# A change to a kernel

A Trainium2 kernel in Tile for eight cores. Each change is traced through the code before it is run; then its result is given, and at the end why.

## The inputs

From the reference program:

~~~python
kernel_name = 'mk_audio_tower_d1_tok_audfeat256_r4_027551'
~~~

The reference program's inputs, by name, type and shape, before any split over the cores:

~~~text
x: bfloat16 [128, 375, 64]
L0_tok_A_log: bfloat16 [3, 64, 64]
L0_tok_D: bfloat16 [3, 64]
L0_tok_W_dbc: bfloat16 [3, 129, 64]
L0_tok_W_dt: bfloat16 [3, 64, 1]
L0_tok_b_dt: bfloat16 [3, 64]
L0_attn_Lambda_re: bfloat16 [64]
L0_attn_Lambda_im: bfloat16 [64]
L0_attn_B: bfloat16 [64, 64, 2]
L0_attn_C: bfloat16 [64, 64, 2]
L0_attn_D: bfloat16 [64]
L0_attn_log_step: bfloat16 [64, 1]
L0_ffn_router_w: bfloat16 [32, 64]
L0_ffn_router_b: bfloat16 [32]
L0_ffn_W1: bfloat16 [32, 64, 16]
L0_ffn_b1: bfloat16 [32, 16]
L0_ffn_W2: bfloat16 [32, 16, 64]
L0_ffn_b2: bfloat16 [32, 64]
~~~

## The kernel

This version passes the check below.

~~~python
import ml_dtypes
import numpy as np
from concourse import mybir
BF = mybir.dt.bfloat16
F32 = mybir.dt.float32
F16 = mybir.dt.float16
I32 = mybir.dt.int32
ALU = mybir.AluOpType
ACT = mybir.ActivationFunctionType
AX = mybir.AxisListType
STEPS = (372, 186, 93)
UB = (16, 8, 8)
NU = (3, 2, 2)
NS = (4, 2, 2)
GATE = 60
MB = (7, 5, 5)
PRE = (1, 1, 1)
CAPS = {"misc": 2, "u": 2, "y": 1, "H": 5}
PIECES = ((0, 8), (8, 11), (11, 12))
TWO_PI = 6.2831850
def input_shard_spec():
    return {"x": (("core_a", "core_b", "hbm"), None, None)}
def _consts():
    p = np.arange(128)
    t8, bp = (p // 8) % 8, p % 8
    cols = {}
    cols["ident"] = np.eye(128)
    cols["i2"] = (p[:, None] % 64 == np.arange(64)[None]).astype(float)
    cols["m8t"] = (t8[:, None] == np.arange(8)[None]).astype(float)
    cols["m8"] = (bp[:, None] == np.arange(8)[None]).astype(float)
    h = p // 64
    c = np.arange(64)
    ct, cb, ch = c // 16, (c // 2) % 8, c % 2
    cols["spair"] = 0.5 * ((t8[:, None] // 2 == ct) & (bp[:, None] == cb) & (h[:, None] == ch))
    c = np.arange(128)
    ct, cb, ch = c // 16, (c // 2) % 8, c % 2
    cols["sfull"] = 1.0 * ((t8[:, None] == ct) & (bp[:, None] == cb) & (h[:, None] == ch))
    cols["ones"] = np.ones((128, 128))
    c = np.arange(512)
    cols["ec"] = np.where(p[:, None] == c[None] // 16, -1e30, 0.0)
    cols["nio"] = np.broadcast_to(32.0 - np.arange(32)[None], (128, 32))
    cols["tt"] = np.broadcast_to(np.arange(96.0)[None], (128, 96))
    off, arrs, o = {}, [], 0
    for k, v in cols.items():
        off[k] = (o, v.shape[1])
        o += v.shape[1]
        arrs.append(v.astype(np.float32))
    return off, np.ascontiguousarray(np.concatenate(arrs, 1)).astype(ml_dtypes.bfloat16)
def kernel(tc, ins, outs):
    nc = tc.nc
    with tc.sbuf_pool(name="cst", bufs=1) as cst, tc.psum_pool(
        name="ps", bufs=1
    ) as ps:
        _body(tc, nc, ins, outs, cst, ps)
def _body(tc, nc, ins, outs, cst, ps):
    V, S, G, T = nc.vector, nc.scalar, nc.gpsimd, nc.tensor
    off, carr = _consts()
    x = ins["x"]
    ct = cst.tile([128, carr.shape[1]], BF, name="ct")
    cd = nc.inline_tensor(carr)
    def K(name, rows=128):
        o, n = off[name]
        return ct[0:rows, o : o + n]
    NXT = 47
    xr = cst.tile([128, NXT, 64], BF, name="xr")
    V.memset(xr[:, NXT - 1, :], 0.0)
    def load_x(eng, k):
        for h in range(2):
            eng.dma_start(
                out=xr[64 * h : 64 * h + 64, k, :],
                in_=x[8 * h : 8 * h + 8, 8 * k : 8 * k + 8, :].rearrange("b t e -> t b e"),
            )
    def load_x_rest(k0):
        xv = x[:, 0:368, :].rearrange("b (k t) e -> b t k e", t=8)
        for i in range(8):
            for h in range(2):
                nc.sync.dma_start(
                    out=xr[64 * h + 8 * i : 64 * h + 8 * i + 8, k0:46, :],
                    in_=xv[8 * h : 8 * h + 8, i, k0:46, :],
                )
        for h in range(2):
            nc.sync.dma_start(
                out=xr[64 * h : 64 * h + 32, 46, :],
                in_=x[8 * h : 8 * h + 8, 368:372, :].rearrange("b t e -> t b e"),
            )
    pre0 = S.preload_act_table_set("natural_log_exp_and_others")
    al = cst.tile([128, 3, 64], BF, name="al")
    wr = cst.tile([128, 3, 64], BF, name="wr")
    wd = cst.tile([1, 3, 64], BF, name="wd")
    wt = cst.tile([1, 3, 64], BF, name="wt")
    bd = cst.tile([128, 3], BF, name="bd")
    brow = cst.tile([128, 3, 64], BF, name="brow")
    V.memset(brow[:], 0.0)
    for h in range(2):
        nc.sync.dma_start(out=al[64 * h : 64 * h + 64, :, :], in_=ins["L0_tok_A_log"][:, :, :].rearrange("l e n -> e l n"))
    G.dma_start(out=ct[:], in_=cd[:, :])
    load_x(nc.sync, 0)
    load_x(nc.sync, 1)
    nc.sync.dma_start(out=wr[:], in_=ins["L0_tok_W_dbc"][:, 1:129, :].rearrange("l c e -> c l e"))
    G.dma_start(out=wd[:], in_=ins["L0_tok_W_dbc"][:, 0:1, :].rearrange("l c e -> c l e"))
    G.dma_start(out=wt[:], in_=ins["L0_tok_W_dt"][:, :, :].rearrange("l e c -> c l e"))
    for h in range(2):
        G.dma_start(out=brow[64 * h : 64 * h + 1, :, :], in_=ins["L0_tok_b_dt"][:, :].unsqueeze(0))
        nc.sync.dma_start(out=bd[64 * h : 64 * h + 64, :].unsqueeze(2), in_=ins["L0_tok_D"][:, :].rearrange("l e -> e l").unsqueeze(2))
    for k in range(2, 6):
        load_x(nc.sync, k)
    load_x_rest(6)
    prm = cst.tile([128, 3], BF, name="prm")
    for h in range(2):
        for i, nm in enumerate(("L0_attn_Lambda_re", "L0_attn_Lambda_im")):
            nc.sync.dma_start(out=prm[64 * h : 64 * h + 64, i : i + 1], in_=ins[nm][:].unsqueeze(1))
        nc.sync.dma_start(out=prm[64 * h : 64 * h + 64, 2:3], in_=ins["L0_attn_log_step"][:, :])
    bt = cst.tile([64, 64, 2], BF, name="bt")
    cc = cst.tile([64, 64, 2], BF, name="cc")
    dd = cst.tile([64, 1], BF, name="dd")
    rw = cst.tile([32, 64], BF, name="rw")
    w1 = cst.tile([65, 512], BF, name="w1")
    w2 = cst.tile([128, 4, 64], BF, name="w2")
    b2w = cst.tile([32, 64], BF, name="b2w")
    rwt = cst.tile([65, 32], BF, name="rwt")
    nc.sync.dma_start(out=bt[:], in_=ins["L0_attn_B"][:, :, :])
    nc.sync.dma_start(out=cc[:], in_=ins["L0_attn_C"][:, :, :])
    nc.sync.dma_start(out=dd[:], in_=ins["L0_attn_D"][:].unsqueeze(1))
    nc.sync.dma_start(out=rw[:], in_=ins["L0_ffn_router_w"][:, :])
    nc.sync.dma_start(out=rwt[64:65, :], in_=ins["L0_ffn_router_b"][:].unsqueeze(0))
    nc.sync.dma_start(out=w1[0:64, :].rearrange("d (e h) -> d e h", h=16), in_=ins["L0_ffn_W1"][:, :, :].rearrange("e d h -> d e h"))
    nc.sync.dma_start(out=w1[64:65, :], in_=ins["L0_ffn_b1"][:, :].flatten().unsqueeze(0))
    nc.sync.dma_start(out=w2[:], in_=ins["L0_ffn_W2"][:, :, :].flatten_outer_dims().rearrange("(c p) d -> p c d", p=128))
    nc.sync.dma_start(out=b2w[:], in_=ins["L0_ffn_b2"][:, :])
    ident = K("ident")
    i2 = K("i2")
    def bank(i):
        return ps.tile([128, 512], F32, name=f"bank{i}")
    sc = cst.tile([128, 16], F32, name="sc")
    ang = cst.tile([128, 2, 96], F32, name="ang")
    angi = cst.tile([128, 2, 96], I32, name="angi")
    trig = cst.tile([128, 2, 96], F32, name="trig")
    cosT, sinT = trig[:, 0, :], trig[:, 1, :]
    ob = cst.tile([128, 12, 64], BF, name="ob")
    gat = [nc.dram_tensor(f"gat{i}", [128, 512 * (k1 - k0)], BF) for i, (k0, k1) in enumerate(PIECES[:-1])]
    gat.append(cst.tile([128, 64 * (STEPS[2] - 8 * PIECES[-1][0])], BF, name="gat"))
    with tc.issue_after(pre0.ins):
        with tc.sbuf_pool(name="wk", bufs=2) as wk, tc.sbuf_pool(name="mp", bufs=1) as mp:
            _main(**{k: v for k, v in locals().items()})
def _main(tc, nc, ins, outs, mp, wk, ps, V, S, G, T, K, xr, al, wr, wd, wt, bd, brow, prm, ang, angi, bt, cc, dd, rw, w1, w2, b2w, rwt,
          ident, i2, bank, sc, trig, NXT, ob, gat, **_):
    lre, lim, dl, r_, thn = (sc[:, i : i + 1] for i in range(5))
    cosT, sinT = trig[:, 0, :], trig[:, 1, :]
    bdf = mp.tile([128, 3], F32, name="bdf")
    G.tensor_copy(out=bdf[:], in_=bd[:])
    abf = mp.tile([128, 3, 64], BF, name="abf")
    HS = (slice(0, 64), slice(64, 128))
    S.activation(out=abf[:].rearrange("p l n -> p (l n)"), in_=al[:].rearrange("p l n -> p (l n)"), func=ACT.Exp)
    W = []
    def wu_piece(eng, wu, l, e0, e1):
        eng.tensor_tensor(
            out=wu[:, e0:e1, :],
            in0=abf[:, l, :].unsqueeze(1).to_broadcast([128, e1 - e0, 64]),
            in1=i2[:, e0:e1].unsqueeze(2).to_broadcast([128, e1 - e0, 64]),
            op=ALU.mult,
        )
    for l in range(3):
        wu = mp.tile([128, 64, 64], BF, name=f"wu{l}")
        wall = mp.tile([128, 192], BF, name=f"wall{l}")
        dup = mp.tile([128, 128], BF, name=f"dup{l}")
        p = bank(l)
        for hs in HS:
            T.matmul(p[hs, 0:64], lhsT=wd[:, l, :], rhs=wt[:, l, :], start=True, stop=True)
        for hs in HS:
            T.matmul(p[hs, 64:192], lhsT=wr[:, l, :], rhs=ident, start=True, stop=True)
        V.tensor_copy(out=wall[:], in_=p[:, 0:192])
        V.tensor_scalar(
            out=dup[:].rearrange("p (b e) -> p b e", b=2), in0=i2.unsqueeze(1).to_broadcast([128, 2, 64]),
            scalar1=bdf[:, l : l + 1], scalar2=0.5 if l < 2 else 1.0, op0=ALU.mult, op1=ALU.mult,
        )
        if l == 0:
            wu_piece(V, wu, 0, 0, 40)
            wu_piece(G, wu, 0, 40, 64)
        W.append((wu, wall[:, 0:64], wall[:, 64:192], dup))
    xT = [None] + [mp.tile([128, n * 64], BF, name=f"xT{l}") for l, n in ((1, 24), (2, 12))]
    x0t = {}
    for l, n in ((1, 186), (2, 93)):
        V.memset(xT[l][:, 8 * n :], 0.0)
    ct2 = [[mp.tile([128, 8, 8, 2], BF, name=f"ct2{l}_{i}") for i in range(NS[l])] for l in range(3)]
    xd = [[mp.tile([128, 8, 8, 2], BF, name=f"xd{l}_{i}") for i in range(NS[l])] for l in range(3)]
    for l in range(3):
        for tl in ct2[l] + xd[l]:
            V.memset(tl[:], 0.0)
    nblk = [(s + 7) // 8 for s in STEPS]
    sch = Sched()
    add = sch.add
    E = mybir.EngineType
    groups = [((0, 256), (256, 512)), ((0, 512),), ((0, 512),)]
    blk = [[dict() for _ in range(n)] for n in nblk]
    mt = [dict(), dict(), dict()]
    xav = [dict(), dict(), dict()]
    stepop = [dict(), dict(), dict()]
    brel = [dict(), dict(), dict()]
    aops = [dict(), dict(), dict()]
    ublk = [[dict() for _ in range((s + UB[l] - 1) // UB[l])] for l, s in enumerate(STEPS)]
    def xload(k0):
        ks = range(k0, min(k0 + 2, NXT))
        n = 64 * len(ks)
        st = {}
        def pe():
            st["p"] = bank(sch.bank)
            for i, k in enumerate(ks):
                for hs in HS:
                    T.matmul(st["p"][hs, 64 * i : 64 * i + 64], lhsT=xr[hs, k, :], rhs=i2[hs, :], start=True, stop=True)
        def ev():
            x0t[k0 // 2] = xt = wk.tile([128, 128], BF, name="xT0", bufs=4)
            if n < 128:
                V.memset(xt[:, n:], 0.0)
            S.activation(out=xt[:, 0:n], in_=st["p"][:, 0:n], func=ACT.Copy)
        vt = 8 * k0 - 40
        war = [brel[0][k0 - 7]] if k0 >= 8 else []
        o = add("PM", 66, war, pe, vt, acquire="misc", ni=8)
        o = add("A", 158, [o], ev, vt, release="misc")
        for k in ks:
            xav[0][k] = [o]
    def ufront(l, kb):
        wu, w2b, wbc, dup = W[l]
        ub = UB[l]
        N = 8 * ub
        sc_ = 2**l
        vt = sc_ * ub * kb - 14
        xv = lambda: x0t[kb][:] if l == 0 else xT[l][:, N * kb : N * kb + N]
        B = ublk[l][kb]
        subs = [k for k in range(kb * ub // 8, (kb + 1) * ub // 8) if k < nblk[l]]
        war = []
        if kb >= NU[l]:
            war = [stepop[l][ub * (kb - NU[l] + 1) - 2]]
        if kb >= 2:
            war.append(aops[l][kb - 2])
        xdep = [o for k in subs for o in xav[l][k]]
        def pe1():
            p = B["p"] = bank(sch.bank)
            for i, hs in enumerate(HS):
                T.matmul(p[hs, 0:N], lhsT=w2b[hs], rhs=xv()[hs], start=True, stop=False, skip_group_check=True)
            for hs in HS:
                T.matmul(p[hs, 0:N], lhsT=brow[hs, l, :], rhs=K("ones")[hs, 0:N], start=False, stop=True, skip_group_check=True)
        def abs_():
            B["sp"] = wk.tile([128, 128], F32, name="sp", bufs=3)
            S.activation(out=B["sp"][:, 0:N], in_=B["p"][:, 0:N], func=ACT.Abs)
        def exp_():
            S.activation(out=B["sp"][:, 0:N], in_=B["sp"][:, 0:N], func=ACT.Exp, scale=-1.0)
        def ln_():
            S.activation(out=B["sp"][:, 0:N], in_=B["sp"][:, 0:N], func=ACT.Ln, bias=1.0)
        def dT_():
            B["dT"] = wk.tile([128, N], BF, name=f"dT{l}")
            V.scalar_tensor_tensor(out=B["dT"][:], in0=B["p"][:, 0:N], scalar=0.0, in1=B["sp"][:, 0:N], op0=ALU.max, op1=ALU.add)
        def dxT_():
            B["dxT"] = wk.tile([128, N], BF, name=f"dxT{l}")
            G.tensor_mul(out=B["dxT"][:], in0=B["dT"][:], in1=xv())
        def swap_():
            B["pu"] = bank(sch.bank)
            for i, hs in enumerate(HS):
                T.matmul(B["pu"][HS[1 - i], 0:N], lhsT=i2[hs, :], rhs=B["dT"][hs], start=True, stop=True)
        def dTs_():
            B["dTs"] = wk.tile([128, N], BF, name=f"dTs{l}")
            S.activation(out=B["dTs"][:], in_=B["pu"][:, 0:N], func=ACT.Copy)
        o1 = add("PM", N * 1.03, xdep + war, pe1, vt, acquire="misc", ni=8)
        oa = add("A", 51 + N * 0.834, [o1], abs_, vt)
        oe = add("A", 94 + N * 0.834, [oa], exp_, vt)
        ol = add("A", 94 + N * 0.834, [oe], ln_, vt)
        od = add("V", 68 + N * 1.04, [ol], dT_, vt - 20, release="misc")
        B["dxT_op"] = add("G", 135 + N * 2, [od], dxT_, vt - 20)
        os_ = add("PS", N * 0.52, [od], swap_, vt, acquire="u", ni=4)
        ots = add("A", 51 + N * 0.834, [os_], dTs_, vt, release="u")
        for k in subs:
            sfront(l, k)
        ne = 512 // N
        ng = 64 // ne
        last = None
        for g in range(ng):
            def u1(lo, g=g):
                if lo == 0:
                    B[f"u{g}"] = bank(sch.bank)
                    if g == 0:
                        B["a"] = wk.tile([128, N, 64], F16, name=f"a{l}", bufs=NU[l])
                for i in range(lo, lo + ne // 2):
                    for j, hs in enumerate(HS):
                        T.matmul(B[f"u{g}"][HS[1 - j], N * i : N * i + N], lhsT=wu[hs, ne * g + i, :], rhs=B["dTs"][hs], start=True, stop=True)
            def ex(g=g):
                S.activation(
                    out=B["a"][:, :, ne * g : ne * g + ne].rearrange("p c e -> p e c"),
                    in_=B[f"u{g}"][:].rearrange("p (e c) -> p e c", e=ne),
                    func=ACT.Exp,
                    scale=-1.0,
                )
            v = vt + sc_ * g / 2
            o = add("PS", 133, [ots] + wuop[l] + ([last] if last else []), lambda f=u1: f(0), v, acquire="u", ni=2 * ne)
            o = add("PS", 133, [o], lambda f=u1: f(ne // 2), v, ni=2 * ne)
            last = o
            ox_ = add("A", 478, [o], ex, v, release="u")
        aops[l][kb] = ox_
    def sfront(l, k):
        wu, w2b, wbc, dup = W[l]
        sc_ = 2**l
        vt = sc_ * 8 * k - 12
        xv = lambda: x0t[k // 2][:, 64 * (k % 2) : 64 * (k % 2) + 64] if l == 0 else xT[l][:, 64 * k : 64 * k + 64]
        B = blk[l][k]
        kb, r = divmod(k, UB[l] // 8)
        U = ublk[l][kb]
        ns = NS[l]
        war = [stepop[l][8 * (k - ns + 1) - 1], brel[l][k - ns]] if k >= ns else []
        c2 = B["c2"] = ct2[l][k % ns]
        def pe2():
            p = B["p"] = bank(sch.bank)
            for hs in HS:
                T.matmul(p[hs, 64:192], lhsT=xv()[hs], rhs=wbc[hs, :], start=True, stop=True)
            for hs in HS:
                T.matmul(p[hs, 192:256], lhsT=U["dxT"][hs, 64 * r : 64 * r + 64], rhs=i2[hs, :], start=True, stop=True)
            for hs in HS:
                T.matmul(p[hs, 0:64], lhsT=wbc[hs, 64:128], rhs=xv()[hs], start=True, stop=True)
        def rw_():
            B["rw"] = wk.tile([128, 3, 64], BF, name=f"rw{l}", bufs=ns)
            S.activation(out=B["rw"][:].rearrange("p a e -> p (a e)"), in_=B["p"][:, 64:256], func=ACT.Copy)
        def c2_():
            for h, hs in enumerate(HS):
                S.activation(
                    out=c2[hs, :, :, h],
                    in_=B["p"][hs, 0:64].rearrange("p (t b) -> p t b", b=8),
                    func=ACT.Copy,
                    scale=0.5 if l < 2 else 1.0,
                )
        def cb_():
            junk = wk.tile([128, 64], BF, name="junk")
            B["cb"] = wk.tile([128, 1], F32, name=f"cb{l}")
            V.scalar_tensor_tensor(
                out=junk[:], in0=B["rw"][:, 0, :], scalar=1.0, in1=B["rw"][:, 1, :], op0=ALU.mult, op1=ALU.mult, accum_out=B["cb"][:]
            )
        def Bd_():
            B["Bd"] = wk.tile([128, 8, 64], BF, name=f"Bd{l}", bufs=ns)
            G.tensor_mul(
                out=B["Bd"][:],
                in0=B["rw"][:, 0:1, :].to_broadcast([128, 8, 64]),
                in1=K("m8t").unsqueeze(2).to_broadcast([128, 8, 64]),
            )
        def dxd_():
            B["dxd"] = wk.tile([128, 8, 64], BF, name=f"dxd{l}", bufs=ns)
            G.tensor_mul(
                out=B["dxd"][:],
                in0=B["rw"][:, 2:3, :].to_broadcast([128, 8, 64]),
                in1=K("m8").unsqueeze(2).to_broadcast([128, 8, 64]),
            )
        def w_():
            B["w"] = wk.tile([128, 2, 64], BF, name=f"w{l}", bufs=ns)
            G.tensor_scalar(
                out=B["w"][:], in0=B["rw"][:, 2:3, :].to_broadcast([128, 2, 64]), scalar1=B["cb"][:], scalar2=None, op0=ALU.mult
            )
        def xd_():
            for h, hs in enumerate(HS):
                G.tensor_copy(out=xd[l][k % ns][hs, :, :, h], in_=xv()[hs].rearrange("p (t b) -> p t b", b=8))
        o1 = add("PM", 137, xav[l][k] + war + [U["dxT_op"]], pe2, vt, acquire="misc", ni=12)
        orw = add("A", 211, [o1], rw_, vt)
        oc = add("A", 160, [o1, orw], c2_, vt, release="misc")
        oB = add("G", 995, [orw], Bd_, vt)
        oD = add("G", 995, [orw], dxd_, vt)
        ocb = add("V", 135, [orw], cb_, vt + 10)
        ow = add("G", 500, [ocb], w_, vt + 10)
        ox = add("G", 352, xav[l][k] + war, xd_, vt + 10)
        B["ops"] = dict(Bd=oB, dxd=oD, w=ow, c2=oc, xd=ox)
    def steps(l, t):
        k, i = divmod(t, 8)
        sc_ = 2**l
        vt = sc_ * t + 60 * l
        B = blk[l][k]
        t1 = t + 1
        k1 = t1 // UB[l]
        if t1 >= STEPS[l]:
            return
        mb = MB[l]
        r1 = t1 % UB[l]
        ng = len(groups[l])
        outs_ = []
        for gi, (lo, hi) in enumerate(groups[l]):
            key = (t, gi)
            n = hi - lo
            st = {}
            def outer(lo=lo, hi=hi, st=st):
                st["H"] = H = bank(sch.bank)
                for hs in HS:
                    T.matmul(
                        H[hs, 0 : hi - lo],
                        lhsT=B["Bd"][hs, i, :],
                        rhs=B["dxd"][hs].rearrange("p b e -> p (b e)")[:, lo:hi],
                        start=True,
                        stop=t == 0,
                        skip_group_check=True,
                    )
            def idm(lo=lo, hi=hi, st=st):
                for hs in HS:
                    T.matmul(st["H"][hs, 0 : hi - lo], lhsT=i2[hs, :], rhs=mt[l][t // 2][hs, t % 2, lo:hi], start=False, stop=True, skip_group_check=True)
            def mul(lo=lo, hi=hi, st=st, gi=gi):
                if (t1 % 2 == 0 or t1 == 1) and gi == 0:
                    mt[l][t1 // 2] = wk.tile([128, 2, 512], BF, name=f"m{l}", bufs=mb)
                a1 = ublk[l][k1]["a"]
                V.tensor_tensor(
                    out=mt[l][t1 // 2][:, t1 % 2, lo:hi],
                    in0=st["H"][:, 0 : hi - lo],
                    in1=a1[:, 8 * r1 : 8 * r1 + 8, :].rearrange("p b e -> p (b e)")[:, lo:hi],
                    op=ALU.mult,
                )
            prev = [stepop[l][(t - 1, gi)]] if t > 0 else []
            before = [stepop[l][(t - PRE[l], gi)]] if t >= PRE[l] else []
            o = add("PM", n * 0.513, before + [B["ops"]["Bd"], B["ops"]["dxd"]], outer, vt + sc_ * (PRE[l] - 1), acquire="H", ni=4, crit=l == 0 and PRE[l] == 1)
            if t > 0:
                o = add("PM", n * 0.513, prev + [o], idm, vt, ni=4, crit=l == 0)
            deps = [o, aops[l][k1]]
            if gi == 0 and (t1 % 2 == 0 or t1 == 1):
                j = t1 // 2 - mb
                if j >= 0:
                    deps.append(brel[l][(2 * j + 1) // 8])
            elif gi > 0:
                deps.append(outs_[0])
            o = add("V", 602 if n == 512 else 335, deps, mul, vt, release="H", crit=l == 0)
            stepop[l][(t, gi)] = o
            outs_.append(o)
        stepop[l][t] = outs_[-1]
    def burst(l, k):
        lo8, hi = 8 * k, min(8 * k + 8, STEPS[l])
        sc_ = 2**l
        vt = sc_ * (hi + 2)
        B = blk[l][k]
        n = 64 if l < 2 else 128
        ops = B["ops"]
        def c():
            y = B["y"] = bank(sch.bank)
            T.matmul(
                y[:, 0:n], lhsT=B["w"][:].rearrange("p a e -> p (a e)"), rhs=K("spair" if l < 2 else "sfull"),
                start=True, stop=False, skip_group_check=True,
            )
            xz, dup = xd[l][k % NS[l]], W[l][3]
            for s in range(2 if l < 2 else 1):
                rhs = xz[:, s::2, :, :] if l < 2 else xz[:]
                T.matmul(y[:, 0:n].rearrange("p (t b h) -> p t b h", b=8, h=2), lhsT=dup[:], rhs=rhs, start=False, stop=False, skip_group_check=True)
            for t in range(max(lo8, 1), hi):
                i = t % 8
                co = 16 * (i // 2 if l < 2 else i)
                for q in range(4):
                    T.matmul(
                        y[:, co + 4 * q : co + 4 * q + 4],
                        lhsT=mt[l][t // 2][:, t % 2, 128 * q : 128 * q + 128],
                        rhs=B["c2"][:, i, 2 * q : 2 * q + 2, :].rearrange("p a b -> p (a b)"),
                        start=False,
                        stop=t == hi - 1 and q == 3,
                        skip_group_check=True,
                    )
        ts = [t for t in range(max(lo8, 1), hi)]
        o = add("PC", 110 + 108 * len(ts), [ops["w"], ops["c2"], ops["xd"]] + [stepop[l][t - 1] for t in ts[-1:]], c, vt, acquire="y", ni=6 + 8 * len(ts))
        nt = hi - lo8
        if l < 2:
            nt //= 2
            def ev():
                for h, hs in enumerate(HS):
                    src = B["y"][hs, 0:64].rearrange("p (t q a b) -> p t q a b", q=4, a=2, b=2)[:, 0:nt, :, h, :]
                    dst = xT[l + 1][hs, 32 * k : 32 * k + 8 * nt].rearrange("p (t q b) -> p t q b", q=4, b=2)
                    S.activation(out=dst, in_=src, func=ACT.Copy)
            o = add("A", 156, [o], ev, vt, release="y")
            xav[l + 1].setdefault(k // 2, []).append(o)
        else:
            def ev():
                for h in range(2):
                    src = B["y"][HS[h], 0:128].rearrange("p (t q a b) -> p t q a b", q=4, a=2, b=2)[:, 0:nt, :, h, :]
                    dst = x3[HS[h], k % 4, 0:nt, :].rearrange("p t (b q a) -> p t q a b", b=2, q=4)[:, :, :, h, :]
                    S.activation(out=dst, in_=src, func=ACT.Copy)
            o = add("A", 210, [o] + ([rop[k - 4]] if k >= 4 else []), ev, vt, release="y")
            chunk(k, o)
        brel[l][k] = o
    lre, lim, dl, r_, thn = (sc[:, i : i + 1] for i in range(5))
    def trig_dl():
        S.activation(out=dl, in_=prm[:, 2:3], func=ACT.Exp)
    def trig_r():
        V.tensor_copy(out=sc[:, 0:2], in_=prm[:, 0:2])
        V.tensor_mul(out=thn, in0=lim, in1=dl)
        V.tensor_scalar(out=ang[:, 1, :], in0=K("tt"), scalar1=thn, scalar2=1.0 / (2.0 * np.pi), op0=ALU.mult, op1=ALU.mult)
        V.tensor_scalar(out=ang[:, 0, :], in0=ang[:, 1, :], scalar1=0.25, scalar2=None, op0=ALU.add)
        V.tensor_copy(out=angi[:], in_=ang[:])
        V.tensor_tensor(out=ang[:], in0=ang[:], in1=angi[:], op=ALU.subtract)
    def trig_sin():
        S.activation(out=r_, in_=lre, func=ACT.Exp, scale=dl)
        S.activation(out=trig[:], in_=ang[:], func=ACT.Sin, scale=TWO_PI)
        S.preload_act_table_set("natural_log_exp_and_others")
    wuop = [[], [], []]
    F = {}
    rop = {}
    scans, fins = {}, {}
    carry = {}
    def ft(name, shape, dt=F32, bufs=1):
        return wk.tile(shape, dt, name=name, bufs=bufs)
    x3 = mp.tile([128, 4, 8, 16], F32, name="x3")
    xnT2 = [mp.tile([65, 128], BF, name=f"xnT{i}") for i in range(2)]
    rm = mp.tile([128, 16, 8], F32, name="rm")
    i2f = mp.tile([128, 64], F32, name="i2f")
    bw = mp.tile([64, 2, 128], BF, name="bw")
    cw = mp.tile([128, 2, 64], BF, name="cw")
    dg = mp.tile([64, 64], BF, name="dg")
    df = mp.tile([64, 1], F32, name="df")
    bb = mp.tile([64, 4, 64], BF, name="bb")
    ccat = mp.tile([64, 2, 2, 64], BF, name="ccat")
    for i in range(2):
        V.memset(xnT2[i][64:65, :], 1.0)
    G.memset(x3[:], 0.0)
    V.tensor_copy(out=i2f[:], in_=i2)
    eps = sc[:, 12:13]
    V.memset(eps, 1e-5)
    def s5_weights(dep):
        lre, lim, dl, r_, thn = (sc[:, i : i + 1] for i in range(5))
        nre, nim, inv, fre, fim, t0, t1 = (sc[0:64, i : i + 1] for i in range(5, 12))
        lr, li, rr = lre[0:64], lim[0:64], r_[0:64]
        c1, s1 = cosT[0:64, 1:2], sinT[0:64, 1:2]
        br, bi = bt[:, :, 0], bt[:, :, 1]
        st = {}
        def g1():
            G.tensor_mul(out=nre, in0=rr, in1=c1)
            G.tensor_scalar(out=nre, in0=nre, scalar1=-1.0, scalar2=None, op0=ALU.add)
            G.tensor_mul(out=nim, in0=rr, in1=s1)
            G.tensor_mul(out=t0, in0=lr, in1=lr)
            G.tensor_mul(out=t1, in0=li, in1=li)
            G.tensor_add(out=t0, in0=t0, in1=t1)
        def v1():
            V.reciprocal(out=inv, in_=t0)
        def g2():
            G.tensor_mul(out=fre, in0=nre, in1=lr)
            G.tensor_mul(out=t0, in0=nim, in1=li)
            G.tensor_add(out=fre, in0=fre, in1=t0)
            G.tensor_mul(out=fre, in0=fre, in1=inv)
            G.tensor_mul(out=fim, in0=nim, in1=lr)
            G.tensor_mul(out=t0, in0=nre, in1=li)
            G.tensor_sub(out=fim, in0=fim, in1=t0)
            G.tensor_mul(out=fim, in0=fim, in1=inv)
        def g3():
            b0 = ft("ta", [128, 128], bufs=2)
            b1 = ft("tb", [128, 128], bufs=2)
            bf = [b0[0:64, 0:64], b0[0:64, 64:128], b1[0:64, 0:64], b1[0:64, 64:128]]
            G.tensor_scalar(out=bf[0], in0=br, scalar1=fre, scalar2=None, op0=ALU.mult)
            G.tensor_scalar(out=bf[1], in0=bi, scalar1=fim, scalar2=None, op0=ALU.mult)
            G.tensor_scalar(out=bf[2], in0=bi, scalar1=fre, scalar2=None, op0=ALU.mult)
            G.tensor_scalar(out=bf[3], in0=br, scalar1=fim, scalar2=None, op0=ALU.mult)
            G.tensor_sub(out=bb[:, 0, :], in0=bf[0], in1=bf[1])
            G.tensor_add(out=bb[:, 1, :], in0=bf[2], in1=bf[3])
            G.tensor_copy(out=bb[:, 2, :], in_=bb[:, 1, :])
            G.tensor_sub(out=bb[:, 3, :], in0=bf[1], in1=bf[0])
        def g4():
            for i, (j, f) in enumerate(((0, 2.0), (1, -2.0), (1, -2.0), (0, -2.0))):
                G.tensor_scalar(out=ccat[:, i // 2, i % 2, :], in0=cc[:, :, j], scalar1=f, scalar2=None, op0=ALU.mult)
            G.tensor_copy(out=df[:], in_=dd[:])
            G.tensor_scalar(out=dg[:], in0=ident[0:64, 0:64], scalar1=df[:], scalar2=None, op0=ALU.mult)
        def g5():
            G.tensor_scalar(out=rm[:].rearrange("p b t -> p (b t)"), in0=ident[:, 0:1].to_broadcast([128, 128]), scalar1=0.0, scalar2=r_, op0=ALU.mult, op1=ALU.add)
            G.memset(rm[:, :, 0:1], 0.0)
        def pe():
            p = st["p"] = bank(sch.bank)
            for i in range(4):
                T.matmul(p[0:64, 64 * i : 64 * i + 64], lhsT=bb[:, i, :], rhs=ident[0:64, 0:64], start=True, stop=True)
        def pe2():
            p = st["p"]
            for i in range(2):
                T.matmul(p[:, 256 + 64 * i : 320 + 64 * i], lhsT=ccat[:, i, :, :].rearrange("p a b -> p (a b)"), rhs=ident[0:64, 0:64], start=True, stop=True)
            T.matmul(p[0:64, 384:416], lhsT=rw[:], rhs=ident[0:32, 0:32], start=True, stop=True)
        def cp():
            p = st["p"]
            S.activation(out=bw[:].rearrange("p a b -> p (a b)"), in_=p[0:64, 0:256], func=ACT.Copy)
            S.activation(out=cw[:].rearrange("p a b -> p (a b)"), in_=p[:, 256:384], func=ACT.Copy)
            S.activation(out=rwt[0:64, :], in_=p[0:64, 384:416], func=ACT.Copy)
        o = add("G", 900, [dep], g1, 50)
        o = add("V", 90, [o], v1, 50)
        o = add("G", 1200, [o], g2, 52)
        o = add("G", 2200, [o], g3, 52)
        o = add("G", 2000, [o], g4, 52)
        o5 = add("G", 500, [o], g5, 52)
        o = add("PC", 250, [o], pe, 52, acquire="y", ni=8)
        o = add("PC", 250, [o], pe2, 52, ni=6)
        o = add("A", 600, [o], cp, 52, release="y")
        return [o, o5]
    def chunk(k, evop):
        chunk_(k, evop)
        for i, (k0, k1) in enumerate(PIECES):
            if k == k1 - 1:
                gather(i)
    def chunk_(k, evop):
        C = {}
        vt = 2000 + k
        c2b = 2
        LK = "misc"
        def ln(src, dst_name):
            def bn():
                C["st"] = ft("lnst", [128, 6], bufs=2)
                C["mv"] = ft("lnmv", [128, 2], bufs=2)
                V.bn_stats(out=C["st"][:], in_=C[src][:])
                V.bn_aggr(out=C["mv"][:], in_=C["st"][:])
            def lnl():
                C["rs"] = ft("lnrs", [128, 1], bufs=2)
                S.activation(out=C["rs"][:], in_=C["mv"][:, 1:2], func=ACT.Ln, bias=eps)
            def lne():
                S.activation(out=C["rs"][:], in_=C["rs"][:], func=ACT.Exp, scale=-0.5)
            def ap():
                C[dst_name] = ft(dst_name, [128, 64], BF, c2b)
                V.tensor_scalar(out=C[dst_name][:], in0=C[src][:], scalar1=C["mv"][:, 0:1], scalar2=C["rs"][:], op0=ALU.subtract, op1=ALU.mult)
            return bn, lnl, lne, ap
        def seq(o, ops):
            for eng, dur, fn, kw in ops:
                o = add(eng, dur, o if isinstance(o, list) else [o], fn, vt, **kw)
            return o
        def R():
            C["p"] = bank(sch.bank)
            T.matmul(C["p"][:, 0:64], lhsT=x3[:, k % 4, :, :].rearrange("p t b -> p (t b)"), rhs=i2f[:], start=True, stop=True)
        def Rc():
            C["R"] = ft("Rk", [128, 64], bufs=c2b)
            S.activation(out=C["R"][:], in_=C["p"][:, 0:64], func=ACT.Copy)
        o = rop[k] = add("PC", 400, [evop, stepop[0][GATE]] + ([fins[k - 2]] if k >= 2 else []), R, vt, acquire=LK, ni=2)
        o = add("A", 104, [o], Rc, vt, release=LK)
        l1, l2, l3, l4 = ln("R", "un")
        def tr():
            C["p"] = bank(sch.bank)
            T.matmul(C["p"][0:64, 0:128], lhsT=C["un"][:], rhs=ident, start=True, stop=True)
        def trc():
            C["uT"] = ft("uT", [64, 128], BF, c2b)
            S.activation(out=C["uT"][:], in_=C["p"][0:64, 0:128], func=ACT.Copy)
        def Bu():
            C["p"] = bank(sch.bank)
            for i in range(2):
                T.matmul(C["p"][:, 128 * i : 128 * i + 128], lhsT=bw[:, i, :], rhs=C["uT"][:], start=True, stop=True)
        def tab(tb_):
            return tb_[:, 8 * k : 8 * k + 8]
        def rot():
            C["ta"] = ft("ta", [128, 128], bufs=2)
            C["tb"] = ft("tb", [128, 128], bufs=2)
            for i, (nm, tb_) in enumerate((("ta", cosT), ("tb", sinT))):
                V.tensor_tensor(
                    out=C[nm][:].rearrange("p (b t) -> p t b", t=8),
                    in0=C["p"][:, 128 * i : 128 * i + 128].rearrange("p (t b) -> p t b", b=16),
                    in1=tab(tb_).unsqueeze(2).to_broadcast([128, 8, 16]),
                    op=ALU.mult,
                )
        def zadd():
            C["zin"] = ft("zin", [128, 16, 8])
            V.tensor_tensor(out=C["zin"][:].rearrange("p b t -> p (b t)"), in0=C["ta"][:], in1=C["tb"][:], op=ALU.add)
            if k:
                V.scalar_tensor_tensor(
                    out=C["zin"][:, :, 0], in0=carry["z"][:, :, 7], scalar=sc[:, 3:4], in1=C["zin"][:, :, 0], op0=ALU.mult, op1=ALU.add
                )
        def scan():
            C["z"] = carry["z"] = ft("z", [128, 16, 8], bufs=2)
            fl = lambda t_: t_[:].rearrange("p b t -> p (b t)")
            V.tensor_tensor_scan(out=fl(C["z"]), data0=fl(rm), data1=fl(C["zin"]), initial=0.0, op0=ALU.mult, op1=ALU.add)
        def wab(nm, tb_, eng):
            def f():
                C[nm] = ft(nm, [128, 128], BF, c2b)
                eng.tensor_tensor(
                    out=C[nm][:].rearrange("p (t b) -> p b t", b=16),
                    in0=C["z"][:],
                    in1=tab(tb_).unsqueeze(1).to_broadcast([128, 16, 8]),
                    op=ALU.mult,
                )
            return f
        def X4p():
            C["p"] = bank(sch.bank)
            o_ = C["p"][:, 0:64]
            T.matmul(o_, lhsT=C["uT"][:], rhs=dg[:], start=True, stop=False)
            T.matmul(o_, lhsT=C["wa"][:], rhs=cw[:, 0, :], start=False, stop=False)
            T.matmul(o_, lhsT=C["wb"][:], rhs=cw[:, 1, :], start=False, stop=True)
        def X4():
            C["X4"] = ft("X4", [128, 64], bufs=c2b)
            V.tensor_tensor(out=C["X4"][:], in0=C["p"][:, 0:64], in1=C["R"][:], op=ALU.add)
        o = seq(
            o,
            [
                ("V", 220, l1, {}),
                ("A", 95, l2, {}),
                ("A", 95, l3, {}),
                ("V", 160, l4, {}),
                ("PC", 66, tr, dict(acquire=LK, ni=2)),
                ("A", 158, trc, dict(release=LK)),
            ],
        )
        o = seq(
            [o] + F["w"],
            [
                ("PC", 132, Bu, dict(acquire=LK, ni=4)),
                ("V", 400, rot, dict(release=LK)),
            ],
        )
        o = seq([o] + ([scans[k - 1]] if k else []), [("V", 280, zadd, {}), ("V", 330, scan, {})])
        scans[k] = o
        oa = add("V", 200, [o], wab("wa", cosT, V), vt)
        ob_ = add("G", 400, [o], wab("wb", sinT, G), vt)
        o = add("PC", 100, [oa, ob_], X4p, vt, acquire=LK, ni=6)
        o = add("V", 133, [o], X4, vt, release=LK)
        m1, m2, m3, m4 = ln("X4", "xn")
        def tr2():
            C["p"] = bank(sch.bank)
            T.matmul(C["p"][0:64, 0:128], lhsT=C["xn"][:], rhs=ident, start=True, stop=True)
        def tr2c():
            S.activation(out=xnT2[k % 2][0:64, :], in_=C["p"][0:64, 0:128], func=ACT.Copy)
        def lgp():
            C["p"] = bank(sch.bank)
            T.matmul(C["p"][:, 0:32], lhsT=xnT2[k % 2][:], rhs=rwt[:], start=True, stop=True)
        def route():
            lg = C["p"][:, 0:32]
            C["mx"] = ft("mx", [128, 2], bufs=2)
            eq = ft("eq", [128, 32], BF, 2)
            V.tensor_reduce(out=C["mx"][:, 0:1], in_=lg, axis=AX.X, op=ALU.max)
            V.scalar_tensor_tensor(out=eq[:], in0=lg, scalar=C["mx"][:, 0:1], in1=K("nio"), op0=ALU.is_equal, op1=ALU.mult)
            C["eq"] = eq
        def route2():
            V.tensor_reduce(out=C["mx"][:, 1:2], in_=C["eq"][:], axis=AX.X, op=ALU.max)
            C["noh"] = ft("noh", [128, 32], BF, c2b)
            V.tensor_scalar(out=C["noh"][:], in0=K("nio"), scalar1=C["mx"][:, 1:2], scalar2=None, op0=ALU.not_equal)
        def tr3():
            C["p"] = bank(sch.bank)
            T.matmul(C["p"][0:32, 0:128], lhsT=C["noh"][:], rhs=ident, start=True, stop=True)
        def tr3c():
            C["nohT"] = ft("nohT", [32, 128], BF, c2b)
            C["ohT"] = ft("ohT", [32, 128], BF, c2b)
            S.activation(out=C["nohT"][:], in_=C["p"][0:32, 0:128], func=ACT.Copy)
            S.activation(out=C["ohT"][:], in_=C["p"][0:32, 0:128], func=ACT.Identity, scale=-1.0, bias=1.0)
        def hp():
            C["p"] = bank(sch.bank)
            for q in range(4):
                o_ = C["p"][:, 128 * q : 128 * q + 128]
                T.matmul(o_, lhsT=w1[:, 128 * q : 128 * q + 128], rhs=xnT2[k % 2][:], start=True, stop=False)
                T.matmul(o_, lhsT=K("ec", 32)[:, 128 * q : 128 * q + 128], rhs=C["nohT"][:], start=False, stop=True)
        def relu():
            C["h"] = ft("hT", [128, 512], BF, c2b)
            S.activation(out=C["h"][:], in_=C["p"][:], func=ACT.Relu)
        def outp():
            C["p"] = bank(sch.bank)
            o_ = C["p"][:, 0:64]
            T.matmul(o_, lhsT=C["ohT"][:], rhs=b2w[:], start=True, stop=False)
            for q in range(4):
                T.matmul(o_, lhsT=C["h"][:, 128 * q : 128 * q + 128], rhs=w2[:, q, :], start=False, stop=q == 3)
        def fin():
            V.scalar_tensor_tensor(out=ob[:, k, :], in0=C["p"][:, 0:64], scalar=0.0, in1=C["X4"][:], op0=ALU.max, op1=ALU.add)
        fins[k] = seq(
            o,
            [
                ("V", 220, m1, {}),
                ("A", 95, m2, {}),
                ("A", 95, m3, {}),
                ("V", 160, m4, {}),
                ("PC", 66, tr2, dict(acquire=LK, ni=2)),
                ("A", 158, tr2c, dict(release=LK)),
                ("PC", 30, lgp, dict(acquire=LK, ni=2)),
                ("V", 200, route, dict(release=LK)),
                ("V", 170, route2, {}),
                ("PC", 66, tr3, dict(acquire=LK, ni=2)),
                ("A", 320, tr3c, dict(release=LK)),
                ("PC", 530, hp, dict(acquire=LK, ni=16)),
                ("A", 478, relu, dict(release=LK)),
                ("PC", 170, outp, dict(acquire=LK, ni=10)),
                ("V", 135, fin, dict(release=LK)),
            ],
        )
    def gather(i):
        k0, k1 = PIECES[i]
        nt = min(8 * k1, STEPS[2]) - 8 * k0
        def f():
            ga = gat[i][:, :]
            with tc.collective(replica_groups=[list(range(8))], shared_outs=[ga], sems=1) as cx:
                rs = cx.sems[0]
                inc = 0
                for t0 in range(0, nt, 8):
                    n = min(8, nt - t0)
                    inc += cx.remote_dma_broadcast_einops(
                        ga[:, 64 * t0 : 64 * (t0 + n)].rearrange("p (t e) -> p t e", e=64),
                        ob[0 : 16 * n, k0 + t0 // 8, :],
                        remote_sem=rs,
                        repeat="R (t b) e -> S (R b) t e",
                        sizes=dict(t=n, b=16),
                    )
                cx.wait_inc(rs, inc, acquire=[ga])
            nc.sync.dma_start(out=outs[0][:, 8 * k0 : 8 * k0 + nt, :].rearrange("b t e -> b (t e)"), in_=ga)
        add("G", 300, [fins[k1 - 1]], f, 2000 + k1)
    for l in range(3):
        if l == 1:
            o = add("A", 150, [stepop[0][40]], trig_dl, 40)
            o = add("V", 1000, [o], trig_r, 40)
            F["w"] = s5_weights(add("A", 3000, [o], trig_sin, 40))
        if l:
            for e0 in range(0, 64, 16):
                fn = lambda l=l, e0=e0: wu_piece(G, W[l][0], l, e0, e0 + 16)
                wuop[l].append(add("G", 1800, [stepop[0][12 * l - 12]], fn, 20 * l - 20))
        if l == 0:
            for k0 in (0, 2, 4, 6):
                xload(k0)
        ufront(l, 0)
        for k in range(nblk[l]):
            for t in range(8 * k, min(8 * k + 8, STEPS[l])):
                if (t + 1) % UB[l] == 0 and t + 1 < STEPS[l]:
                    ufront(l, (t + 1) // UB[l])
                steps(l, t)
            burst(l, k)
            if l == 0 and k % 2 and k + 7 < NXT:
                xload(k + 7)
    with tc.manual_schedule(engines={E.PE, E.DVE, E.Activation, E.Pool}):
        sch.run()
class Sched:
    LAT = {"PM": 250.0, "PS": 250.0, "PC": 250.0, "V": 140.0, "A": 190.0, "G": 190.0}
    SAME = {"PM": 0.0, "PS": 0.0, "PC": 0.0, "V": 70.0, "A": 140.0, "G": 70.0}
    PE = ("PM", "PS", "PC")
    def __init__(self):
        self.ops = []
        self.locks = {k: [0.0] * n for k, n in CAPS.items()}
        self.banks = {i: 0.0 for i in range(8)}
        self.held = set()
    def add(self, eng, dur, deps, emit, vt, acquire=None, release=None, ni=0, crit=False):
        o = _Op(eng, dur, deps, emit, vt, acquire, release, len(self.ops), ni)
        o.crit = crit
        if release:
            todo = list(deps)
            while not (todo[0].acquire == release and todo[0] not in self.held):
                todo += todo.pop(0).deps
            o.hold = todo[0]
            self.held.add(o.hold)
        self.ops.append(o)
        return o
    def take(self, st):
        ready = [(f, i) for i, f in self.banks.items() if f <= st]
        i = max(ready)[1] if ready else min((f, i) for i, f in self.banks.items())[1]
        del self.banks[i]
        return i
    def give(self, i, t):
        self.banks[i] = t
    def run(self):
        free = {k: 0.0 for k in self.LAT}
        pe, mode, slots, block = 0.0, 0, 0, 0.0
        avail = []
        for o in self.ops:
            ds = {id(d): d for d in o.deps}.values()
            o.n = len(ds)
            for d in ds:
                d.succ.append(o)
            if o.n == 0:
                avail.append(o)
        left = len(self.ops)
        while left:
            best = None
            for o in avail:
                if o.eng in self.PE:
                    m = int(o.eng == "PC")
                    f = max(free["PM"], free["PS"]) if m or mode else free[o.eng]
                    if m != mode:
                        f += 109
                    st = max(o.ready, f, pe)
                    if slots + o.ni > 256:
                        st = max(st, block + 3650)
                else:
                    st = max(o.ready, free[o.eng])
                if o.acquire:
                    fr = self.locks[o.acquire]
                    if not fr:
                        continue
                    if not self.banks:
                        continue
                    st = max(st, min(fr), min(self.banks.values()))
                key = (st - (100.0 if o.crit else 0.0), o.vt, o.idx)
                if best is None or key < best[0]:
                    best = (key, st, o)
            _, st, o = best
            avail.remove(o)
            left -= 1
            if o.acquire:
                o.bank = self.take(st)
                self.bank = o.bank
            o.emit()
            fin = st + o.dur
            if o.eng in self.PE:
                pe = st
                slots += o.ni
                if slots > 256:
                    slots -= 256
                    block = max(st, block + 3650)
                mode = int(o.eng == "PC")
                if mode:
                    free["PM"] = free["PS"] = fin
                else:
                    free[o.eng] = fin
            else:
                free[o.eng] = fin
            if o.acquire:
                fr = self.locks[o.acquire]
                fr.remove(min(fr))
            if o.release:
                self.locks[o.release].append(fin + self.LAT[o.eng])
                self.give(o.hold.bank, fin + self.LAT[o.eng])
            for s in o.succ:
                s.n -= 1
                same = s.eng == o.eng or (s.eng in self.PE and o.eng in self.PE)
                s.ready = max(s.ready, fin + (self.SAME if same else self.LAT)[o.eng])
                if s.n == 0:
                    avail.append(s)
class _Op:
    def __init__(self, eng, dur, deps, emit, vt, acquire, release, idx, ni):
        self.eng, self.dur, self.deps, self.emit, self.vt = eng, dur, deps, emit, vt
        self.acquire, self.release, self.idx, self.ni = acquire, release, idx, ni
        self.succ, self.ready, self.n = [], 0.0, 0
~~~

## The check

Each version is built for the chip and then run in the instruction-level simulator with its race detector on. The run must end, and the outputs must be finite and agree with the reference within bounds. A version can fail by a data race, a semaphore race, a deadlock, NaN or inf, wrong values, a read of memory that it has not written, or a refusal by the build. The simulator fills memory that was never written with NaN and refuses most reads of bytes that still belong to an earlier tile. Tile gives a tile its slot at its first write; tiles of one tag take their slots in the order in which the code first writes them, while other ready work may be reordered; a deadlock over slots is found when the kernel is built. The race detector takes semaphore waits and drains, with what follows from them, as order. Queue order serves between TensorE's matmuls and transposes, except in the row-tile case below; on another engine it does not order a compute instruction's write after an earlier compute instruction's read, whatever the distance. It also counts as data races, when nothing orders them, two engines on one PSUM bank and 32-partition quadrant, reads included; two matmuls from different row tiles of one tiling mode into one bank and quadrant; and two Pool instructions in which different Q7 cores both read or both write the same 16 partitions, the cores being counted from each operand's start partition. A wait on an engine's compute instruction covers its earlier compute instructions. Most reads of SBUF or PSUM bytes last written under another tensor's name are refused, padding included.

## Change 1, to the kernel above

~~~diff
--- before.py
+++ after.py
@@ -15,7 +15,7 @@
 GATE = 60
 MB = (7, 5, 5)
 PRE = (1, 1, 1)
-CAPS = {"misc": 2, "u": 2, "y": 1, "H": 5}
+CAPS = {"misc": 2, "u": 2, "y": 1, "H": 5, "h": 1}
 PIECES = ((0, 8), (8, 11), (11, 12))
 TWO_PI = 6.2831850
 def input_shard_spec():
@@ -503,8 +503,6 @@
         V.memset(xnT2[i][64:65, :], 1.0)
     G.memset(x3[:], 0.0)
     V.tensor_copy(out=i2f[:], in_=i2)
-    eps = sc[:, 12:13]
-    V.memset(eps, 1e-5)
     def s5_weights(dep):
         lre, lim, dl, r_, thn = (sc[:, i : i + 1] for i in range(5))
         nre, nim, inv, fre, fim, t0, t1 = (sc[0:64, i : i + 1] for i in range(5, 12))
@@ -590,15 +588,13 @@
                 C["mv"] = ft("lnmv", [128, 2], bufs=2)
                 V.bn_stats(out=C["st"][:], in_=C[src][:])
                 V.bn_aggr(out=C["mv"][:], in_=C["st"][:])
-            def lnl():
+            def rstd():
                 C["rs"] = ft("lnrs", [128, 1], bufs=2)
-                S.activation(out=C["rs"][:], in_=C["mv"][:, 1:2], func=ACT.Ln, bias=eps)
-            def lne():
-                S.activation(out=C["rs"][:], in_=C["rs"][:], func=ACT.Exp, scale=-0.5)
+                G.tensor_scalar(out=C["rs"][:], in0=C["mv"][:, 1:2], scalar1=1e-5, scalar2=-0.5, op0=ALU.add, op1=ALU.pow)
             def ap():
                 C[dst_name] = ft(dst_name, [128, 64], BF, c2b)
                 V.tensor_scalar(out=C[dst_name][:], in0=C[src][:], scalar1=C["mv"][:, 0:1], scalar2=C["rs"][:], op0=ALU.subtract, op1=ALU.mult)
-            return bn, lnl, lne, ap
+            return bn, rstd, ap
         def seq(o, ops):
             for eng, dur, fn, kw in ops:
                 o = add(eng, dur, o if isinstance(o, list) else [o], fn, vt, **kw)
@@ -611,7 +607,7 @@
             S.activation(out=C["R"][:], in_=C["p"][:, 0:64], func=ACT.Copy)
         o = rop[k] = add("PC", 400, [evop, stepop[0][GATE]] + ([fins[k - 2]] if k >= 2 else []), R, vt, acquire=LK, ni=2)
         o = add("A", 104, [o], Rc, vt, release=LK)
-        l1, l2, l3, l4 = ln("R", "un")
+        l1, l2, l3 = ln("R", "un")
         def tr():
             C["p"] = bank(sch.bank)
             T.matmul(C["p"][0:64, 0:128], lhsT=C["un"][:], rhs=ident, start=True, stop=True)
@@ -668,9 +664,8 @@
             o,
             [
                 ("V", 220, l1, {}),
-                ("A", 95, l2, {}),
-                ("A", 95, l3, {}),
-                ("V", 160, l4, {}),
+                ("G", 110, l2, {}),
+                ("V", 160, l3, {}),
                 ("PC", 66, tr, dict(acquire=LK, ni=2)),
                 ("A", 158, trc, dict(release=LK)),
             ],
@@ -688,7 +683,7 @@
         ob_ = add("G", 400, [o], wab("wb", sinT, G), vt)
         o = add("PC", 100, [oa, ob_], X4p, vt, acquire=LK, ni=6)
         o = add("V", 133, [o], X4, vt, release=LK)
-        m1, m2, m3, m4 = ln("X4", "xn")
+        m1, m2, m3 = ln("X4", "xn")
         def tr2():
             C["p"] = bank(sch.bank)
             T.matmul(C["p"][0:64, 0:128], lhsT=C["xn"][:], rhs=ident, start=True, stop=True)
@@ -713,18 +708,26 @@
             T.matmul(C["p"][0:32, 0:128], lhsT=C["noh"][:], rhs=ident, start=True, stop=True)
         def tr3c():
             C["nohT"] = ft("nohT", [32, 128], BF, c2b)
+            S.activation(out=C["nohT"][:], in_=C["p"][0:32, 0:128], func=ACT.Copy)
+        def tr3d():
             C["ohT"] = ft("ohT", [32, 128], BF, c2b)
-            S.activation(out=C["nohT"][:], in_=C["p"][0:32, 0:128], func=ACT.Copy)
             S.activation(out=C["ohT"][:], in_=C["p"][0:32, 0:128], func=ACT.Identity, scale=-1.0, bias=1.0)
-        def hp():
-            C["p"] = bank(sch.bank)
+        def hp1():
+            C["ph"] = bank(sch.bank)
             for q in range(4):
-                o_ = C["p"][:, 128 * q : 128 * q + 128]
-                T.matmul(o_, lhsT=w1[:, 128 * q : 128 * q + 128], rhs=xnT2[k % 2][:], start=True, stop=False)
-                T.matmul(o_, lhsT=K("ec", 32)[:, 128 * q : 128 * q + 128], rhs=C["nohT"][:], start=False, stop=True)
+                T.matmul(
+                    C["ph"][:, 128 * q : 128 * q + 128], lhsT=w1[:, 128 * q : 128 * q + 128], rhs=xnT2[k % 2][:],
+                    start=q == 0, stop=False, skip_group_check=True,
+                )
+        def hp2():
+            for q in range(4):
+                T.matmul(
+                    C["ph"][:, 128 * q : 128 * q + 128], lhsT=K("ec", 32)[:, 128 * q : 128 * q + 128], rhs=C["nohT"][:],
+                    start=False, stop=True, skip_group_check=True,
+                )
         def relu():
             C["h"] = ft("hT", [128, 512], BF, c2b)
-            S.activation(out=C["h"][:], in_=C["p"][:], func=ACT.Relu)
+            S.activation(out=C["h"][:], in_=C["ph"][:], func=ACT.Relu)
         def outp():
             C["p"] = bank(sch.bank)
             o_ = C["p"][:, 0:64]
@@ -733,26 +736,30 @@
                 T.matmul(o_, lhsT=C["h"][:, 128 * q : 128 * q + 128], rhs=w2[:, q, :], start=False, stop=q == 3)
         def fin():
             V.scalar_tensor_tensor(out=ob[:, k, :], in0=C["p"][:, 0:64], scalar=0.0, in1=C["X4"][:], op0=ALU.max, op1=ALU.add)
-        fins[k] = seq(
+        o = seq(
             o,
             [
                 ("V", 220, m1, {}),
-                ("A", 95, m2, {}),
-                ("A", 95, m3, {}),
-                ("V", 160, m4, {}),
+                ("G", 110, m2, {}),
+                ("V", 160, m3, {}),
                 ("PC", 66, tr2, dict(acquire=LK, ni=2)),
                 ("A", 158, tr2c, dict(release=LK)),
-                ("PC", 30, lgp, dict(acquire=LK, ni=2)),
+            ],
+        )
+        o1 = add("PC", 30, [o], lgp, vt, acquire=LK, ni=2)
+        oh = add("PC", 430, [o, o1], hp1, vt, acquire="h", ni=8)
+        o = seq(
+            o1,
+            [
                 ("V", 200, route, dict(release=LK)),
                 ("V", 170, route2, {}),
                 ("PC", 66, tr3, dict(acquire=LK, ni=2)),
-                ("A", 320, tr3c, dict(release=LK)),
-                ("PC", 530, hp, dict(acquire=LK, ni=16)),
-                ("A", 478, relu, dict(release=LK)),
-                ("PC", 170, outp, dict(acquire=LK, ni=10)),
-                ("V", 135, fin, dict(release=LK)),
+                ("A", 158, tr3c, {}),
             ],
         )
+        oo = add("A", 158, [o], tr3d, vt, release=LK)
+        o = seq([o, oh], [("PC", 430, hp2, dict(ni=8)), ("A", 478, relu, dict(release="h"))])
+        fins[k] = seq([o, oo], [("PC", 170, outp, dict(acquire=LK, ni=10)), ("V", 135, fin, dict(release=LK))])
     def gather(i):
         k0, k1 = PIECES[i]
         nt = min(8 * k1, STEPS[2]) - 8 * k0
@@ -769,10 +776,11 @@
                         remote_sem=rs,
                         repeat="R (t b) e -> S (R b) t e",
                         sizes=dict(t=n, b=16),
+                        exact_deps=True,
                     )
                 cx.wait_inc(rs, inc, acquire=[ga])
             nc.sync.dma_start(out=outs[0][:, 8 * k0 : 8 * k0 + nt, :].rearrange("b t e -> b (t e)"), in_=ga)
-        add("G", 300, [fins[k1 - 1]], f, 2000 + k1)
+        add("G", 1100 + 40 * (k1 - k0), [fins[k1 - 1]], f, 2000 + k1)
     for l in range(3):
         if l == 1:
             o = add("A", 150, [stepop[0][40]], trig_dl, 40)
~~~

### Trace

Step 1. Hunks in order.
- `CAPS` gains `"h": 1`, a new bank lock beside misc 2, u 2, y 1, H 5.
- `eps = sc[:, 12:13]` and its memset go.
- `lnl`/`lne` (ACT Ln, then Exp) become `rstd`, one Pool `tensor_scalar` with add 1e-5 then pow -0.5. Tags `lnrs`, `lnmv`.
- The lists for `l1..` and `m1..` shrink to three entries, the middle one on "G".
- `tr3c` splits into `tr3c` (`nohT`) and `tr3d` (`ohT`).
- `hp` splits into `hp1` (w1 part, `start=q == 0`, into `C["ph"]`) and `hp2` (ec part, accumulating). `relu` reads `ph`.
- The tail of `chunk_` is rewired with `o1`, `oh`, `oo` and a new `fins[k]`.
- The broadcast gets `exact_deps=True`, and the gather op's modelled duration goes from 300 to 1100 + 40 per chunk.

Step 2. `eps`: is any reader left? Its only use was `bias=eps` in `lnl`, which is gone. The s5 scalars take columns 5 to 11 and `r_` is column 3, so column 12 is neither written nor read.

Step 3. `rstd` legality. `C["mv"][:, 1:2]` is SBUF F32 [128,1], written by `V.bn_aggr` in the preceding op, and the output is SBUF F32 from `ft("lnrs", ...)`. Pool touches no PSUM here. Two immediates give (var+1e-5)^-0.5, which equals exp(-0.5 ln(var+1e-5)). With var = 0 the result is about 316, finite. The Trainium skill does not say whether Pool takes pow; no printed line forbids it. Both operands start at partition 0, so each Q7 core reads and writes its own 16 partitions, and the next reader, `ap`, is on VectorE. Generated semaphores cover V to G and G to V.

Step 4. Slots of `lnst`, `lnmv` and `lnrs`, bufs=2, two tiles per chunk. Order for chunks 0 and 1 run apart: R0, X0, R1, X1. X1 takes X0's slot, whose last reader, for `lnmv` and `lnrs`, is `m3` of chunk 0. Could Pool backlog put `m2` of chunk 0 after chunk 1's first write of X1? X1 lies behind chunk 1's own `l2` and `wb`, both on Pool. `m2` of chunk 0 is ready earlier than `l2` of chunk 1 and has the lower `vt` (2000 against 2001), so the key picks it first. For chunk k+2, `R` waits on `fins[k-2]` in its own numbering, that is, on chunk k. At most two chunks overlap.

Step 5. Who holds which lock? `route`, release misc: deps `[o1]`, where `lgp` acquired misc, so that is the hold. `oo`, release misc: `todo=[tr3c]`, which has no acquire; it is replaced by `[tr3]`, which acquired misc and is unheld. `relu`, release h: `[hp2]` becomes `[tr3c, oh]`, then `[oh, tr3]`, and `oh.acquire == "h"` matches. `fin`: `[outp]` acquired misc. Each acquire has exactly one release, and `tr3c` now carries none, so the `tr3` bank stays held until `tr3d` has read it.

Step 6. Is `C["p"]` overwritten too early? `lgp` sets it and `route` reads it. `tr3` sets it two ops later. `tr3c` and `tr3d` read it. `outp` sets it next, with deps `[relu, oo]`, so after `tr3d`. `hp1` may be emitted between `lgp` and `route`, or after `tr3`, but it writes `C["ph"]` only. `hp2` acquires nothing and does not touch `sch.bank`.

Step 7. Written bits in the h bank. `hp1` q=0: `start=True`, M=128, so `first_mm` clears the whole 2 KiB bank over four quadrants, as the Trainium skill's PSUM page states, and writes columns 0..127. q=1,2,3: start False, bits clear at 128..511, hence overwrite and set. `hp2` q=0..3: bits set, hence add. Could another matmul clear the bank in between? `take` deletes the bank from `self.banks` until `give` at `relu`, so no other op gets it. The sum w1·xn + (-1e30)·noh matches the old one. `xnT2[k % 2][64:65]` stays 1.0, and rows 0..63 come from `tr2c`, on which `oh` depends.

Step 8. Row tiles: K=65 in `hp1`, K=32 in `hp2`, both starting at partition 0. These are not two different row positions of one tiling mode, and the TensorE page states that matmuls start and complete in program order. `relu` on ACT follows `hp2` through the tile dependency.

Step 9. Can `nohT`, `ohT`, `hT` or `xnT2` be rewritten early? All last reads (`hp2`, `outp`, `hp1`) precede `fins[k]`: `hp1` through `oh` into `hp2`, `tr3d` through `oo`. Chunk k+2 starts after `fins[k]`.

Step 10. Can the scheduler run out of banks? Lock caps sum to 11 over 8 banks. With PRE=1 each (l, gi) has at most one `outer` open, so H holds 4: two for level 0, one each for levels 1 and 2. The worst hold is 4+2+1+1 = 8 with u waiting, and `mul` waits on `aops` that need u. Misc holders (`ev`, `dT_`, `c2_`, `Rc`, `trc`, `rot`, `X4`, `tr2c`, `route`, `tr3d`, `fin`) release without acquiring anything, so banks return and u proceeds. An h holder waits only for `tr3`, which needs misc, and misc drains. The y holder in level 2 waits on `rop[k-4]`, which needs misc and older `fins`; h serves those in turn. No cycle closes. `best` is therefore never None from this.

Step 11. Emission is one linear order, and each wait points to something emitted earlier. Does the gather block chunk 11's new Pool ops? Gather 1 waits for peers' chunks 8..10, all emitted before it on each identical core; chunk 11 is not needed for it, so no cross-core cycle forms.

Step 12. The gather depends only on `fins[k1-1]`. For piece 1 that is `fins[10]`, which implies `fins[8]` through `R`, but `fins[9]` only by timing. Chunks 9 and 10 are eight level-2 steps apart: near the end each step costs about 263+263+250+602+140 ≈ 1.52 µs, so about 12 µs. Chunk 9 also has the lower `vt` and leads through `scans`. The new tail is shorter for both alike, so chunk 9 stays ahead. For piece 2, only chunk 11 is sent.

Step 13. `exact_deps=True`: its definition is not printed. The source is `ob[0:16*n, k0+t0//8, :]`, written by `fin` into exactly `ob[:, k, :]`. Later `fin` calls write other columns, and pieces of `ga` are disjoint per t0 and per R. Narrower tracking by bytes would still order `fin` before the send, and `wait_inc` with `acquire=[ga]` still guards the output DMA.

Step 14. Modelled Pool time grows slightly. `cb{l}` has two slots while `w_` on Pool reads it; `w_` keeps a far lower `vt` than the chunk ops, so the new 110 ns ops win over it only when they can start earlier.

Step 15. Weighing. No certain fault appears. The residual risks are pow on Pool, the unseen flag, and timing-dependent slot order. The riskiest new access is the `start=False` write of `hp1` for q=1..3, closed by `start=q == 0` clearing the whole bank and by the h hold up to `relu`. The forecast is a pass.

Verdict before the run: it passes the check (chance of passing: 83 in 100).

### Result

The version was refused by the build.

~~~text
AssertionError: tensor_scalar on nc.gpsimd: op0=add and op1=pow must each be one of bypass, add, subtract, mult, max, min, is_equal, is_gt, is_ge, is_le, is_lt, the Pool engine's TENSOR_SCALAR op set (neuron-cc: NCC_IXCG966 "Instruction engine check failed (Pool)"; a bit-vector op pair is a Vector-engine-only form there, NCC_IBIR766). not_equal and the bit-vector ops run on nc.vector.tensor_scalar; divide, pow, mod and abs_max on neither engine's tensor_scalar
~~~

## Trying a fix

The message refuses a `tensor_scalar` on `nc.gpsimd` whose `op0` is add and `op1` is pow. The only such call is the new `rstd`, used for both `ln("R", "un")` and `ln("X4", "xn")`. Add is in the Pool set; pow is not. Step 3 of the trace raised pow as an open question and let it pass. The message also rules pow out for `nc.vector.tensor_scalar`, so changing the engine would not cure it. The other printed Pool `tensor_scalar` calls use only mult and add. A repair must supply (var + 1e-5)^-0.5 from operations that build. The passing kernel did so with `Ln`, `bias=eps`, then `Exp` with scale -0.5 on `nc.scalar`. Both stay inside the single op `rstd`, so the three-entry lists remain; `eps` and its memset must return, and the two entries must be charged to "A".

~~~diff
--- before.py
+++ after.py
@@ -504,4 +504,6 @@
     G.memset(x3[:], 0.0)
     V.tensor_copy(out=i2f[:], in_=i2)
+    eps = sc[:, 12:13]
+    V.memset(eps, 1e-5)
     def s5_weights(dep):
         lre, lim, dl, r_, thn = (sc[:, i : i + 1] for i in range(5))
@@ -591,5 +593,6 @@
             def rstd():
                 C["rs"] = ft("lnrs", [128, 1], bufs=2)
-                G.tensor_scalar(out=C["rs"][:], in0=C["mv"][:, 1:2], scalar1=1e-5, scalar2=-0.5, op0=ALU.add, op1=ALU.pow)
+                S.activation(out=C["rs"][:], in_=C["mv"][:, 1:2], func=ACT.Ln, bias=eps)
+                S.activation(out=C["rs"][:], in_=C["rs"][:], func=ACT.Exp, scale=-0.5)
             def ap():
                 C[dst_name] = ft(dst_name, [128, 64], BF, c2b)
@@ -665,5 +668,5 @@
             [
                 ("V", 220, l1, {}),
-                ("G", 110, l2, {}),
+                ("A", 330, l2, {}),
                 ("V", 160, l3, {}),
                 ("PC", 66, tr, dict(acquire=LK, ni=2)),
@@ -741,5 +744,5 @@
             [
                 ("V", 220, m1, {}),
-                ("G", 110, m2, {}),
+                ("A", 330, m2, {}),
                 ("V", 160, m3, {}),
                 ("PC", 66, tr2, dict(acquire=LK, ni=2)),
~~~

No pow remains, and `Ln` and `Exp` with these operands built in the passing kernel. Tile orders the two activations over `C["rs"]`. The modelled 330 is 95 + 140 + 95, so the emission order shifts slightly; no lock or slot count changes. The first fault may hide another: `exact_deps=True` has no printed definition, and the split `hp1`/`hp2` with its "h" lock has not yet been run. The bank clear at `q == 0` and the lock cycle argument look sound, so a pass is likely. Chance of passing: 85 in 100.

The patched version passed the check.

The pass confirms that the refused call was the fault and that `Ln` and `Exp` on ACT satisfy the build and the check; the patched version was not run on a chip. The patch cures the fault for the check. It gives up one part of the change, moving `rstd` to Pool, and the two activations are now scheduled as one op. The other hunks ran only together: none is proven alone, `exact_deps=True` included.

## Why change 1 failed

The deciding rule is the Pool engine's op set for `tensor_scalar`, and it comes from the build's message. It binds `op0` and `op1` separately, so a legal `add` does not carry `pow` with it. The assertion falls at the first `rstd` that `sch.run()` emits; operands, memory and shapes play no part. Before the change, `lnl` and `lne` kept this power on ACT as an `Ln` and an `Exp`, so no Pool call needed it.

On a chip. The build refuses this version, so no program exists and nothing reaches a chip.

The trace in hindsight. Step 3 reached the line and let it go: "no printed line forbids it." The absence of a rule was taken as permission, and the step went on to cores and semaphores. The printed kernel gave a warning: its Pool `tensor_scalar` calls use only add and mult, `not_equal` goes through `V.tensor_scalar`, and the reciprocal square root is spelled as Ln and Exp on ACT. That is a hint, not proof.

Step 15 listed pow as a residual risk yet kept 83.

Step 4 assumes that `m2` of chunk 0 is ready before `l2` of chunk 1 and adds the lower `vt`. The key ranks modelled start before `vt`, and no dependency joins the two ops, so the order is one of timing and not one that the code makes.

Step 10 counts H rightly: each `outer` depends on the previous `mul` of its group, which releases the bank. Its "No cycle closes" is not fully shown. The older `fins` also need `F["w"]`, whose `pe` acquires y, the lock that a level 2 burst from chunk 6 on holds while its `ev` waits on `rop[k-4]`. Only the early modelled time of `s5_weights` keeps that from closing. The patched version keeps the `h` lock and passes, so no deadlock followed there.

To carry over. When a change moves a `tensor_scalar` to Pool or gives it a new ALU op, check each of op0 and op1 against that engine's op set; an op the passing kernel never uses there stays open until a rule allows it. The message rules `pow` out for `tensor_scalar` on both Pool and VectorE.
